# A change to a kernel

A Trainium2 kernel in raw Bass. Each change is traced through the code before it is run; then its result is given, and at the end why.

## The inputs

From the reference program:

~~~python
kernel_name = 'mk_cond_resid_d2_seqx_r8_f5f0dd'
_drawn_inputs = setup_inputs
def setup_inputs(seed: int=0):
    np.random.seed(seed)
    _w = jnp.asarray
    def _rec_inputs():
        import jax
        import jax.numpy as jnp
        _rk = jax.random.key(seed)
        x = -7.109e-05 + 0.9999 * jax.random.normal(jax.random.fold_in(_rk, 1), (64, 32, 512), jnp.float32)
        _lenS = 32 - jax.random.randint(jax.random.fold_in(_rk, 7), (64,), 0, max(1, 32 // 4) + 1, jnp.int32)
        _lenS2 = 32 - jax.random.randint(jax.random.fold_in(_rk, 8), (64,), 0, max(1, 32 // 4) + 1, jnp.int32)
        itok_B_0_15 = jax.random.randint(jax.random.fold_in(_rk, 11), (64,), 0, 16, jnp.int32)
        itok_B_0_2 = jax.random.randint(jax.random.fold_in(_rk, 12), (64,), 0, 3, jnp.int32)
        return (x, itok_B_0_15, itok_B_0_2)
    x, itok_B_0_15, itok_B_0_2 = _rec_inputs()
    def _L0_cond_setup():
        import jax, jax.numpy as jnp
        import numpy as np
        NUM_CONDITIONS = 16
        IN_CH = 32
        OUT_CH = 32
        B = 64
        T = 512
        key = jax.random.key(seed)
        k_x, k_w, k_c = jax.random.split(key, 3)
        x = jax.random.normal(k_x, (B, IN_CH, T), dtype=jnp.float32)
        bound = float(np.sqrt(6.0 / IN_CH))
        weights = jax.random.uniform(k_w, (NUM_CONDITIONS, IN_CH, OUT_CH), dtype=jnp.float32, minval=-bound, maxval=bound)
        condition = jax.random.randint(k_c, (B,), 0, NUM_CONDITIONS, dtype=jnp.int64)
        return {'x': x, 'weights': weights, 'condition': condition}
    _L0_cond_all = _L0_cond_setup()
    _L0_cond_in = {k: v for k, v in _L0_cond_all.items() if k in ('weights',)}
    del _L0_cond_all
    def _L1_cond_setup():
        import jax, jax.numpy as jnp
        import numpy as np
        B, S, D_IN, D_OUT = (4, 256, 512, 512)
        R, NUM_LABELERS = (32, 5)
        LORA_SCALING = 16 / 32
        key = jax.random.key(seed)
        k1, k2, k3, k4, k5 = jax.random.split(key, 5)
        x = jax.random.normal(k1, (B, S, D_IN), dtype=jnp.float32)
        labeler_index = jax.random.randint(k2, (B,), 0, NUM_LABELERS, dtype=jnp.int64)
        W = jax.random.normal(k3, (D_OUT, D_IN), dtype=jnp.float32) * 0.02
        lora_A = jax.random.normal(k4, (NUM_LABELERS, D_IN, R), dtype=jnp.float32) * 0.02
        lora_B_w = jax.random.normal(k5, (D_OUT, R), dtype=jnp.float32) * 0.02
        return {'x': x, 'labeler_index': labeler_index, 'W': W, 'lora_A': lora_A, 'lora_B_w': lora_B_w}
    _L1_cond_all = _L1_cond_setup()
    _L1_cond_in = {k: v for k, v in _L1_cond_all.items() if k in ('W', 'lora_A', 'lora_B_w')}
    del _L1_cond_all
    return {'x': x, 'itok_B_0_15': itok_B_0_15, 'itok_B_0_2': itok_B_0_2, 'L0_cond_weights': _L0_cond_in['weights'], 'L1_cond_W': _L1_cond_in['W'], 'L1_cond_lora_A': _L1_cond_in['lora_A'], 'L1_cond_lora_B_w': _L1_cond_in['lora_B_w']}
def setup_inputs(seed=0):
    import zlib
    import numpy as np
    out = dict(_drawn_inputs(seed))
    spreads = {}
    factors = {}
    for name, (base, spread) in spreads.items():
        noise = np.random.default_rng([zlib.crc32(name.encode()), seed]).standard_normal(out[name].shape)
        drawn = base * np.exp(spread * noise) if base else spread * noise
        out[name] = jnp.asarray(drawn.astype(out[name].dtype))
    for name, factor in factors.items():
        out[name] = (out[name] * factor).astype(out[name].dtype)
    return out
~~~

## The kernel

This version passes the check below.

~~~python
from contextlib import ExitStack
import concourse.bass as bass
from concourse import mybir
F32 = mybir.dt.float32
F32R = mybir.dt.float32r
I32 = mybir.dt.int32
ALU = mybir.AluOpType
COPY = mybir.ActivationFunctionType.Copy
P = 128
def conditioned_lora_kernel(nc, x, cond, label, W0, W, A, Bw, out):
    B, S, T = x.shape
    NL, _, R = A.shape
    O = W.shape[0]
    BT = P // S
    TILES = B // BT
    PAIRS = TILES // 2
    QUADS = TILES // 4
    QS = 4 * BT
    HS = QS // 2
    C = T // P
    OC = O // P
    Q = P // R
    WARM = 6
    H = O // 2
    LAST = TILES - 2
    W_ORDER = (1, 0, 3, 2)
    assert S == R == 32 and T == O == 512
    J = T // Q
    assert J == P and C == J // R and C == Q and OC == Q
    x_pair = x.rearrange("(k b) s (q j) -> k q s b j", b=2 * BT, q=Q)
    x_tile = x.rearrange("(k b) s t -> k (b s) t", b=BT)
    x_two = x.rearrange("(k u b) s t -> k (b s) u t", u=2, b=BT)
    out_tile = out.rearrange("(k b) s t -> k (b s) t", b=BT)
    A_cols = A.rearrange("l (p c) r -> p l (c r)", c=C)
    Bw_cols = Bw.rearrange("(p o) r -> p (o r)", o=OC)
    out_rows = out.rearrange("(k b) s t -> k s b t", b=BT)
    W0_rows = W0.rearrange("n c d -> (n c) d")
    with ExitStack() as ctx:
        def sb(name, shape, dt=F32):
            return ctx.enter_context(nc.sbuf_tensor(name, shape, dt))
        def ps(name, shape):
            return ctx.enter_context(nc.psum_tensor(name, shape, F32))
        def sem(name):
            return ctx.enter_context(nc.semaphore(name))
        warm = sb("warm", [P, P], F32R)
        ident = sb("ident", [P, P])
        fold_id = sb("fold_id", [P, R])
        p_num = sb("p_num", [P, 1])
        group = sb("group", [P, 1])
        row_of = sb("row_of", [P, 1])
        cond_i = sb("cond_i", [1, B], I32)
        label_i = sb("label_i", [1, B], I32)
        a_at = sb("a_at", [1, B], I32)
        cond_r = sb("cond_r", [1, B], F32R)
        ones_r = sb("ones_r", [1, P], F32R)
        cond_all = sb("cond_all", [P, B])
        w0_row = sb("w0_row", [P, TILES], I32)
        w_sb = sb("w_sb", [P, OC, T])
        a_sb = sb("a_sb", [P, NL * C * R])
        a_sel = sb("a_sel", [P, B, C * R])
        bw_sb = sb("bw_sb", [P, OC, R])
        bw_rep = sb("bw_rep", [P, OC, Q, R])
        b_stack = sb("b_stack", [P, O], F32R)
        m_hi = sb("m_hi", [P, C, O], F32R)
        m_lo = sb("m_lo", [P, C, O], F32R)
        w0_sel = sb("w0_sel", [P, TILES, S])
        x_rows = sb("x_rows", [P, 2, T])
        x_sb = sb("x_sb", [P, 2, 2, BT, J])
        xt = sb("xt", [P, 3, 2, C, P])
        xt_hi = sb("xt_hi", [P, 2, C, 2 * P], F32R)
        xt_lo = sb("xt_lo", [P, 2, C, 2 * P], F32R)
        mix = sb("mix", [P, 4, S])
        mix_last = sb("mix_last", [P, 2, S])
        xt_last = sb("xt_last", [P, 2, C, P])
        u_sb = sb("u_sb", [P, 4, O])
        low_rep = sb("low_rep", [P, 4, Q, R])
        low_stack = sb("low_stack", [P, 4 * P], F32R)
        y_sb = sb("y_sb", [P, QUADS - 1, BT, O])
        y_two = sb("y_two", [P, BT, H])
        y_last = sb("y_last", [P, 2, O])
        p_four = ps("p_y", [P, 4, O])
        p_y = [p_four[:, i] for i in range(4)]
        p_u = [ps(f"p_u{i}", [P, O]) for i in range(2)]
        p_low = ps("p_low", [P, O])
        p_fold = ps("p_fold", [P, O])
        s_cond_in = sem("s_cond_in")
        s_label_in = sem("s_label_in")
        s_bw_in = sem("s_bw_in")
        s_a_in = sem("s_a_in")
        s_w_in = [sem(f"s_w_in{i}") for i in range(OC)]
        s_rows_in = [sem(f"s_rows_in{i}") for i in range(2)]
        s_x_in = [sem(f"s_x_in{i}") for i in range(2)]
        s_w0_in = [sem(f"s_w0_in{i}") for i in range(QUADS)]
        s_last_in = sem("s_last_in")
        s_w0_last = sem("s_w0_last")
        s_y_out = sem("s_y_out")
        s_warm = sem("s_warm")
        s_pool = sem("s_pool")
        s_group = sem("s_group")
        s_ones = sem("s_ones")
        s_cond = sem("s_cond")
        s_cond_all = sem("s_cond_all")
        s_cond_sb = sem("s_cond_sb")
        s_row_of = sem("s_row_of")
        s_w0_row = sem("s_w0_row")
        s_a_at = sem("s_a_at")
        s_a_pool = sem("s_a_pool")
        s_a_act = sem("s_a_act")
        s_diag = sem("s_diag")
        s_diag_right = sem("s_diag_right")
        s_bw_rep = sem("s_bw_rep")
        s_bT = sem("s_bT")
        s_bhi = sem("s_bhi")
        s_blo = sem("s_blo")
        s_m = sem("s_m")
        s_mhi = sem("s_mhi")
        s_mlo = sem("s_mlo")
        s_rows_t = sem("s_rows_t")
        s_rows_xt = sem("s_rows_xt")
        s_xt = sem("s_xt")
        s_xhi = sem("s_xhi")
        s_xlo = sem("s_xlo")
        s_low = sem("s_low")
        s_low_rep = sem("s_low_rep")
        s_fold = sem("s_fold")
        s_stack = sem("s_stack")
        s_stack_lo = sem("s_stack_lo")
        s_u = sem("s_u")
        s_u_even = sem("s_u_even")
        s_u_odd = sem("s_u_odd")
        s_mix = sem("s_mix")
        s_y = sem("s_y")
        s_y_copied = sem("s_y_copied")
        s_two = sem("s_two")
        s_mix_last = sem("s_mix_last")
        s_last = sem("s_last")
        s_last_xt = sem("s_last_xt")
        s_y_even = sem("s_y_even")
        s_y_odd = sem("s_y_odd")
        left, right = slice(0, H), slice(H, O)
        halves = (left, right)
        blk = ctx.enter_context(nc.Block())
        @blk.sync
        def _(sp):
            def load(p, slot):
                for q in range(Q):
                    sp.dma_start(x_sb[R * q:R * (q + 1), slot].rearrange("s u b j -> s (u b) j"),
                                 x_pair[p, q]).then_inc(s_x_in[slot], 16)
            def store(k):
                sp.wait_ge(s_y_copied, BT * (k + 1))
                for j in range(4):
                    sp.dma_start(out_rows[4 * k + j], y_sb[S * j:S * (j + 1), k]).then_inc(s_y_out, 16)
            def load_next(p):
                sp.wait_ge(s_xt, 2 * (p - 2))
                load(p, p % 2)
            sp.dma_start(x_rows[:, 0], x_tile[0]).then_inc(s_rows_in[0], 16)
            for o in W_ORDER:
                sp.dma_start(w_sb[:, o], W[P * o:P * (o + 1), :]).then_inc(s_w_in[o], 16)
            sp.dma_start(x_rows[:, 1], x_tile[1]).then_inc(s_rows_in[1], 16)
            sp.dma_start(bw_sb[:].rearrange("p o r -> p (o r)"), Bw_cols).then_inc(s_bw_in, 16)
            load(1, 1)
            sp.dma_start(a_sb[:].rearrange("p (l n) -> p l n", l=NL), A_cols).then_inc(s_a_in, 16)
            load(2, 0)
            load_next(3)
            load_next(4)
            sp.wait_ge(s_rows_t, 2)
            sp.dma_start(x_rows[:], x_two[PAIRS - 1]).then_inc(s_last_in, 16)
            load_next(5)
            store(0)
            load_next(6)
            store(1)
            store(2)
            sp.wait_ge(s_two, BT)
            for j in range(4):
                sp.dma_start(out_rows[TILES - 4 + j // 2][:, :, halves[j % 2]],
                             y_two[S * j:S * (j + 1)]).then_inc(s_y_out, 16)
            sp.wait_ge(s_y_even, 1)
            sp.dma_start(out_tile[LAST], y_last[:, 0]).then_inc(s_y_out, 16)
            sp.wait_ge(s_y_odd, 1)
            sp.dma_start(out_tile[LAST + 1][:, left], y_last[:, 1, left]).then_inc(s_y_out, 16)
            sp.wait_ge(s_y_odd, 2)
            sp.dma_start(out_tile[LAST + 1][:, right], y_last[:, 1, right]).then_inc(s_y_out, 16)
            sp.wait_ge(s_y_out, 16 * (4 * (QUADS - 1) + 4 + 3))
        @blk.gpsimd
        def _(pool):
            nc.gpsimd.iota(p_num[:], pattern=[[0, 1]], base=0, channel_multiplier=1,
                           allow_small_or_imprecise_dtypes=True).then_inc(s_pool, 1)
            pool.wait_ge(s_pool, 1)
            nc.gpsimd.memset(ident[:], 0.0).then_inc(s_pool, 1)
            pool.wait_ge(s_pool, 2)
            nc.gpsimd.affine_select(out=ident[:], in_=ident[:], compare_op=ALU.not_equal, fill=1.0, base=0,
                                    pattern=[[-1, P]], channel_multiplier=1).then_inc(s_pool, 1)
            pool.wait_ge(s_pool, 3)
            nc.gpsimd.memset(fold_id[:], 0.0).then_inc(s_pool, 1)
            for j in range(Q):
                pool.wait_ge(s_pool, 4 + j)
                nc.gpsimd.affine_select(out=fold_id[:], in_=fold_id[:], compare_op=ALU.not_equal, fill=1.0,
                                        base=-R * j, pattern=[[-1, R]], channel_multiplier=1).then_inc(s_pool, 1)
            def positions(k):
                first = QS * k
                _, ats = nc.values_load_multi_w_load_instructions(
                    a_at[0:1, first:first + HS], engines=(mybir.EngineType.Pool,), min_val=0,
                    max_val=(NL - 1) * C * R,
                    skip_runtime_bounds_check_because="the label was clamped to 0..NL-1 on the chip")
                return ats
            pool.wait_ge(s_cond_in, 16)
            nc.gpsimd.tensor_copy(cond_r[:], cond_i[:]).then_inc(s_cond, 1)
            pool.wait_ge(s_label_in, 16)
            nc.gpsimd.tensor_scalar(label_i[:], label_i[:], 0, NL - 1, ALU.max, ALU.min).then_inc(s_a_at, 1)
            pool.wait_ge(s_a_at, 1)
            nc.gpsimd.tensor_scalar(a_at[:], label_i[:], C * R, None, ALU.mult).then_inc(s_a_at, 1)
            pool.wait_ge(s_a_at, 2)
            ats = positions(0)
            for o in W_ORDER[2:]:
                pool.wait_ge(s_w_in[o], 16)
                w_diag = w_sb[:, o, P * o:P * (o + 1)]
                nc.gpsimd.tensor_tensor(w_diag, w_diag, ident[:], ALU.add).then_inc(s_diag_right, 1)
            def gather(t):
                nc.gpsimd.indirect_dma_start(
                    out=w0_sel[:, t, :], out_offset=None, in_=W0_rows,
                    in_offset=bass.IndirectOffsetOnAxis(ap=w0_row[:, t:t + 1], axis=0),
                ).then_inc(s_w0_in[t // 4] if t < LAST else s_w0_last, 16)
            def select_a(k, ats):
                first = QS * k
                for i in range(HS):
                    nc.gpsimd.tensor_copy(a_sel[:, first + i], a_sb[:, bass.ds(ats[i], C * R)]).then_inc(s_a_pool, 1)
            def mix_of(k, n=4):
                pool.wait_ge(s_w0_in[k], 16 * n)
                if k:
                    pool.wait_ge(s_y, k)
                nc.gpsimd.tensor_tensor(mix[:, 0:n], w0_sel[:, 4 * k:4 * k + n],
                                        fold_id[:].unsqueeze(1).broadcast_to([P, n, S]), ALU.add).then_inc(s_mix, 1)
            def mix_of_last():
                pool.wait_ge(s_w0_last, 32)
                nc.gpsimd.tensor_tensor(mix_last[:], w0_sel[:, LAST:TILES],
                                        fold_id[:].unsqueeze(1).broadcast_to([P, 2, S]), ALU.add).then_inc(s_mix_last, 1)
            pool.wait_ge(s_group, BT)
            pool.wait_ge(s_row_of, 1)
            pool.wait_ge(s_cond_sb, 1)
            cond_v = cond_all[:].rearrange("p (k b) -> p b k", b=BT)
            for j in range(BT):
                quarter = slice(R * j, R * (j + 1))
                if j:
                    pool.wait_ge(s_w0_row, j)
                nc.gpsimd.tensor_scalar(w0_row[quarter], cond_v[quarter, j], float(S), row_of[quarter, 0:1],
                                        ALU.mult, ALU.add).then_inc(s_w0_row, 1)
            pool.wait_ge(s_w0_row, BT)
            for t in range(4):
                gather(t)
            pool.wait_ge(s_a_in, 16)
            select_a(0, ats)
            select_a(1, positions(1))
            mix_of(0)
            for t in range(4, 8):
                gather(t)
            for t in range(LAST, TILES):
                gather(t)
            select_a(2, positions(2))
            mix_of_last()
            mix_of(1)
            for t in range(8, 12):
                gather(t)
            select_a(3, positions(3))
            mix_of(2)
            for t in range(12, LAST):
                gather(t)
            mix_of(3, LAST - 12)
        @blk.scalar
        def _(act):
            act.dma_start(cond_i[:], cond.unsqueeze(0)).then_inc(s_cond_in, 16)
            act.dma_start(label_i[:], label.unsqueeze(0)).then_inc(s_label_in, 16)
            def split_rows(u, bank):
                act.wait_ge(s_rows_t, u + 1)
                nc.scalar.activation(xt_hi[:, 0, :, P * u:P * (u + 1)],
                                     bank[:].rearrange("p (c r) -> p c r", c=C), COPY).then_inc(s_xhi, 1)
            def split_x(t):
                slot, u = t // 2 % 2, t % 2
                if t < LAST:
                    act.wait_ge(s_xt, t - 1)
                else:
                    act.wait_ge(s_last_xt, u + 1)
                if t >= 4:
                    act.wait_ge(s_u, 2 * (t // 2) - 2)
                full = xt[:, t // 2 % 3, u] if t < LAST else xt_last[:, u]
                nc.scalar.activation(xt_hi[:, slot, :, P * u:P * (u + 1)], full, COPY).then_inc(s_xhi, 1)
            def copy_u(t, bank):
                act.wait_ge(s_u, t + 1)
                nc.scalar.activation(u_sb[:, t % 4], bank[:], COPY).then_inc(s_u_even, 1)
            def copy_y(k, i):
                act.wait_ge(s_y, k + 1)
                nc.scalar.activation(y_sb[:, k, i], p_y[i][:], COPY).then_inc(s_y_copied, 1)
            def split_m(k):
                o = W_ORDER[k]
                act.wait_ge(s_m, k + 1)
                nc.scalar.activation(m_hi[:, :, P * o:P * (o + 1)],
                                     p_y[k][:].rearrange("p (c o) -> p c o", c=C), COPY).then_inc(s_mhi, 1)
            def keep_rows(u, bank):
                act.wait_ge(s_xlo, u + 1)
                nc.scalar.activation(xt[:, 0, u], bank[:].rearrange("p (c r) -> p c r", c=C), COPY).then_inc(s_rows_xt, 1)
            def select_a(k):
                first = QS * k + HS
                if k == 0:
                    act.wait_ge(s_a_at, 2)
                    act.wait_ge(s_a_in, 16)
                _, ats = nc.values_load_multi_w_load_instructions(
                    a_at[0:1, first:first + HS], engines=(mybir.EngineType.Activation,), min_val=0,
                    max_val=(NL - 1) * C * R,
                    skip_runtime_bounds_check_because="the label was clamped to 0..NL-1 on the chip")
                for i in range(HS):
                    nc.scalar.activation(a_sel[:, first + i], a_sb[:, bass.ds(ats[i], C * R)], COPY).then_inc(s_a_act, 1)
            def stack_low(k):
                act.wait_ge(s_fold, k + 1)
                nc.scalar.activation(low_stack[:], p_fold[:], COPY).then_inc(s_stack, 1)
            split_rows(0, p_low)
            for k in range(OC):
                split_m(k)
            split_rows(1, p_fold)
            keep_rows(0, p_low)
            act.wait_ge(s_bw_in, 16)
            nc.scalar.activation(bw_rep[:], bw_sb[:].unsqueeze(2).broadcast_to([P, OC, Q, R]), COPY).then_inc(s_bw_rep, 1)
            keep_rows(1, p_fold)
            split_x(2)
            split_x(3)
            act.wait_ge(s_bT, 1)
            nc.scalar.activation(b_stack[:].rearrange("q (p o) -> q p o", o=OC),
                                 p_y[0][:].rearrange("q (o p) -> q p o", o=OC), COPY, scale=0.5).then_inc(s_bhi, 1)
            select_a(0)
            select_a(1)
            stack_low(0)
            copy_u(0, p_u[0])
            copy_u(2, p_y[2])
            split_x(4)
            split_x(5)
            for k in range(1, QUADS):
                split_x(4 * k + 2)
                split_x(4 * k + 3)
                stack_low(k)
                copy_y(k - 1, 0)
                copy_y(k - 1, 1)
                copy_u(4 * k, p_u[0])
                copy_y(k - 1, 2)
                copy_y(k - 1, 3)
                if k < QUADS - 1:
                    split_x(4 * k + 4)
                    split_x(4 * k + 5)
                    select_a(k + 1)
                if k < QUADS - 1:
                    copy_u(4 * k + 2, p_u[0])
            for i in range(2):
                act.wait_ge(s_y, QUADS)
                nc.scalar.activation(y_two[:, i], p_y[i][:, 0:H], COPY).then_inc(s_two, 1)
            act.wait_ge(s_u, LAST + 1)
            nc.scalar.activation(y_last[:, 0], p_u[0][:], COPY).then_inc(s_y_even, 1)
        @blk.vector
        def _(dve):
            def transpose_x(t):
                p, u = t // 2, t % 2
                slot = p % 2
                if u == 0:
                    dve.wait_ge(s_x_in[slot], 16 * Q * ((p + 1) // 2))
                    if p >= 3:
                        dve.wait_ge(s_xlo, 2 * p - 4)
                        dve.wait_ge(s_low, (p - 3) // 2 + 1)
                nc.vector.transpose(xt[:, p % 3, u].rearrange("p c (b s) -> p c b s", s=S),
                                    x_sb[:, slot, u].rearrange("p b (i c) -> p c b i", c=C)).then_inc(s_xt, 1)
            def transpose_last(u):
                dve.wait_ge(s_last, 1)
                nc.vector.transpose(xt_last[:, u].rearrange("p c (b s) -> p c b s", s=S),
                                    p_four[:, :, J * u:J * (u + 1)].rearrange("p b (i c) -> p c b i", c=C)
                                    ).then_inc(s_last_xt, 1)
            def split_rows(u, bank):
                dve.wait_ge(s_xhi, u + 1)
                cols = slice(P * u, P * (u + 1))
                nc.vector.tensor_tensor(xt_lo[:, 0, :, cols], bank[:].rearrange("p (c r) -> p c r", c=C),
                                        xt_hi[:, 0, :, cols].bitcast(F32), ALU.subtract).then_inc(s_xlo, 1)
            def split_x(t):
                slot, u = t // 2 % 2, t % 2
                dve.wait_ge(s_xhi, t + 1)
                cols = slice(P * u, P * (u + 1))
                full = xt[:, t // 2 % 3, u] if t < LAST else xt_last[:, u]
                nc.vector.tensor_tensor(xt_lo[:, slot, :, cols], full, xt_hi[:, slot, :, cols].bitcast(F32),
                                        ALU.subtract).then_inc(s_xlo, 1)
            def copy_u(t, bank):
                dve.wait_ge(s_u, t + 1)
                nc.vector.tensor_copy(u_sb[:, t % 4], bank[:]).then_inc(s_u_odd, 1)
            def copy_low(k):
                dve.wait_ge(s_low, k + 1)
                nc.vector.tensor_copy(low_rep[:], p_low[:, 0:4 * R].rearrange("p (u r) -> p u r", u=4).unsqueeze(2)
                                      .broadcast_to([P, 4, Q, R])).then_inc(s_low_rep, 1)
            def rest_of_low(k):
                dve.wait_ge(s_stack, k + 1)
                nc.vector.tensor_tensor(low_stack[2 * R:P], p_fold[2 * R:P], low_stack[2 * R:P].bitcast(F32),
                                        ALU.subtract).then_inc(s_stack_lo, 1)
            def diag_w(k):
                o = W_ORDER[k]
                dve.wait_ge(s_w_in[o], 16)
                w_diag = w_sb[:, o, P * o:P * (o + 1)]
                nc.vector.tensor_tensor(w_diag, w_diag, ident[:], ALU.add).then_inc(s_diag, 1)
            def split_m(k):
                o = W_ORDER[k]
                cols = slice(P * o, P * (o + 1))
                dve.wait_ge(s_mhi, k + 1)
                nc.vector.tensor_tensor(m_lo[:, :, cols], p_y[k][:].rearrange("p (c o) -> p c o", c=C),
                                        m_hi[:, :, cols].bitcast(F32), ALU.subtract).then_inc(s_mlo, 1)
            nc.vector.memset(warm[:].bitcast(F32), 1.0).then_inc(s_warm, 1)
            for j in range(BT):
                nc.vector.memset(group[R * j:R * (j + 1)], float(j)).then_inc(s_group, 1)
            dve.wait_ge(s_group, BT)
            dve.wait_ge(s_pool, 1)
            nc.vector.scalar_tensor_tensor(row_of[:], group[:], -float(R), p_num[:], ALU.mult,
                                           ALU.add).then_inc(s_row_of, 1)
            dve.wait_ge(s_warm, 1)
            nc.vector.tensor_copy(ones_r[:], warm[0:1, :].bitcast(F32)).then_inc(s_ones, 1)
            dve.wait_ge(s_pool, 3)
            diag_w(0)
            diag_w(1)
            split_rows(0, p_low)
            split_m(0)
            dve.wait_ge(s_cond_all, 1)
            nc.vector.tensor_copy(cond_all[:], p_fold[:, 0:B]).then_inc(s_cond_sb, 1)
            split_m(1)
            split_m(2)
            split_m(3)
            split_rows(1, p_fold)
            transpose_x(2)
            transpose_x(3)
            split_x(2)
            split_x(3)
            dve.wait_ge(s_bhi, 1)
            for j in (1, 3):
                at = slice(R * j, R * (j + 1))
                nc.vector.scalar_tensor_tensor(b_stack[at].rearrange("q (p o) -> q p o", o=OC),
                                               p_y[0][at].rearrange("q (o p) -> q p o", o=OC), 0.5,
                                               b_stack[at].bitcast(F32).rearrange("q (p o) -> q p o", o=OC),
                                               ALU.mult, ALU.subtract).then_inc(s_blo, 1)
            transpose_x(4)
            transpose_x(5)
            copy_low(0)
            transpose_x(6)
            rest_of_low(0)
            transpose_x(7)
            copy_u(1, p_u[1])
            copy_u(3, p_y[3])
            for k in range(1, QUADS):
                t = 4 * k
                more = k < QUADS - 1
                if t + 4 == LAST - 2:
                    transpose_last(0)
                    transpose_last(1)
                copy_low(k)
                if k == 1:
                    split_x(4)
                    split_x(5)
                if more:
                    transpose_x(t + 4)
                rest_of_low(k)
                split_x(t + 2)
                split_x(t + 3)
                if more:
                    transpose_x(t + 5)
                copy_u(t + 1, p_u[1])
                if more:
                    split_x(t + 4)
                    split_x(t + 5)
                    if t + 6 < LAST:
                        transpose_x(t + 6)
                        transpose_x(t + 7)
                    copy_u(t + 3, p_u[1])
            for i in range(2, BT):
                dve.wait_ge(s_y, QUADS)
                nc.vector.tensor_copy(y_two[:, i], p_y[i][:, 0:H]).then_inc(s_two, 1)
            dve.wait_ge(s_u, LAST + 2)
            nc.vector.tensor_copy(y_last[:, 1, left], p_u[1][:, left]).then_inc(s_y_odd, 1)
            dve.wait_ge(s_u, LAST + 3)
            nc.vector.tensor_copy(y_last[:, 1, right], p_low[:, right]).then_inc(s_y_odd, 1)
        @blk.tensor
        def _(pe):
            mm = nc.tensor.matmul
            def xt_of(t):
                return xt[:, t // 2 % 3, t % 2] if t < LAST else xt_last[:, t % 2]
            def low_group(k, tiles):
                for u in tiles:
                    t = 4 * k + u
                    if u == 0:
                        pe.wait_ge(s_a_pool, HS * (k + 1))
                    if u == 2:
                        pe.wait_ge(s_a_act, HS * (k + 1))
                    if t < 2:
                        pe.wait_ge(s_rows_xt, t + 1)
                    elif t < LAST:
                        pe.wait_ge(s_xt, t - 1)
                    else:
                        pe.wait_ge(s_last_xt, t - LAST + 1)
                    for c in range(C):
                        for b in range(BT):
                            last = mm(p_low[S * b:S * (b + 1), R * u:R * (u + 1)],
                                      xt_of(t)[:, c, S * b:S * (b + 1)],
                                      a_sel[:, BT * t + b, R * c:R * (c + 1)], start=(c == 0), stop=(c == C - 1))
                if u == 3:
                    last.then_inc(s_low, 1)
            def spread_low(k):
                pe.wait_ge(s_low_rep, k + 1)
                for u in range(4):
                    last = mm(p_fold[:, P * u:P * (u + 1)], low_rep[:, u], ident[:], start=(u == 0), stop=(u == 3),
                              is_transpose=True)
                last.then_inc(s_fold, 1)
            def main_tile(bank, slot, u, cols=slice(0, O), half=None, chunks=range(C)):
                to = bank[:, cols]
                rows = slice(P * u, P * (u + 1))
                if half is not None:
                    pe.wait_ge(s_mlo, 2 * half + 2)
                for c in chunks:
                    mm(to, xt_hi[:, slot, c, rows], m_hi[:, c, cols], start=(c == 0 and half != 1), stop=False)
                    mm(to, xt_hi[:, slot, c, rows], m_lo[:, c, cols], start=False, stop=False)
                    mm(to, xt_lo[:, slot, c, rows], m_hi[:, c, cols], start=False, stop=False)
            def delta_tile(bank, u, cols=slice(0, O)):
                mm(bank[:, cols], low_stack[:, P * u:P * (u + 1)], b_stack[:, cols],
                   start=False, stop=True).then_inc(s_u, 1)
            def mix_product(to, cols, i, j, tile, at):
                return mm(to[S * j:S * (j + 1), cols], mix[S * i:S * (i + 1), tile], u_sb[S * i:S * (i + 1), tile, at],
                          start=True, stop=True)
            def mix_quad():
                for i in range(BT):
                    for j in range(4):
                        last = mix_product(p_y[i], slice(0, O), i, j, j, slice(0, O))
                last.then_inc(s_y, 1)
            def mix_two():
                for i in range(BT):
                    for j in range(4):
                        last = mix_product(p_y[i], left, i, j, j // 2, halves[j % 2])
                last.then_inc(s_y, 1)
            def mix_rows_of_last():
                pe.wait_ge(s_last_in, 16)
                pe.wait_ge(s_mix_last, 1)
                for u in range(2):
                    for i in range(BT):
                        for j in range(4):
                            last = mm(p_y[i][S * j:S * (j + 1), J * u:J * (u + 1)], mix_last[S * i:S * (i + 1), u],
                                      x_rows[S * i:S * (i + 1), u, J * j:J * (j + 1)], start=True, stop=True)
                last.then_inc(s_last, 1)
            def transpose_w(k):
                rows_t = w_sb[:, W_ORDER[k]].rearrange("p (t c) -> p c t", c=C)
                for c in range(C):
                    last = mm(p_y[k][:, P * c:P * (c + 1)], rows_t[:, c], ident[:], start=(c == 0), stop=(c == C - 1),
                              is_transpose=True)
                last.then_inc(s_m, 1)
            def transpose_rows(u, bank):
                pe.wait_ge(s_rows_in[u], 16)
                rows_t = x_rows[:, u].rearrange("p (t c) -> p c t", c=C)
                for c in range(C):
                    last = mm(bank[:, P * c:P * (c + 1)], rows_t[:, c], ident[:], start=(c == 0), stop=(c == C - 1),
                              is_transpose=True)
                last.then_inc(s_rows_t, 1)
            def transpose_b(bank):
                pe.wait_ge(s_bw_rep, 1)
                for o in range(OC):
                    last = mm(bank[:, P * o:P * (o + 1)], bw_rep[:, o], ident[:],
                              start=(o == 0), stop=(o == OC - 1), is_transpose=True)
                last.then_inc(s_bT, 1)
            pe.wait_ge(s_warm, 1)
            for i in range(WARM):
                mm(p_low[:], warm[:], warm[:].unsqueeze(1).broadcast_to([P, 4, P]), start=True, stop=True)
            pe.wait_ge(s_pool, 3)
            transpose_rows(0, p_low)
            pe.wait_ge(s_diag, 1)
            transpose_w(0)
            pe.wait_ge(s_cond, 1)
            pe.wait_ge(s_ones, 1)
            mm(p_fold[:, 0:B], ones_r[:], cond_r[:], start=True, stop=True).then_inc(s_cond_all, 1)
            pe.wait_ge(s_diag, 2)
            transpose_w(1)
            pe.wait_ge(s_diag_right, 1)
            transpose_w(2)
            pe.wait_ge(s_diag_right, 2)
            transpose_w(3)
            pe.wait_ge(s_xlo, 1)
            main_tile(p_u[0], 0, 0, left, half=0, chunks=(0, 1))
            pe.wait_ge(s_cond_sb, 1)
            transpose_rows(1, p_fold)
            main_tile(p_u[0], 0, 0, left, half=0, chunks=(2, 3))
            main_tile(p_u[0], 0, 0, right, half=1)
            pe.wait_ge(s_xlo, 2)
            main_tile(p_u[1], 0, 1, left, half=0)
            transpose_b(p_y[0])
            main_tile(p_u[1], 0, 1, right, half=1)
            pe.wait_ge(s_xlo, 3)
            main_tile(p_y[2], 1, 0)
            low_group(0, range(4))
            pe.wait_ge(s_xlo, 4)
            main_tile(p_y[3], 1, 1, chunks=(0,))
            spread_low(0)
            main_tile(p_y[3], 1, 1, chunks=(1, 2, 3))
            low_group(1, (0, 1))
            pe.wait_ge(s_bhi, 1)
            pe.wait_ge(s_blo, 2)
            pe.wait_ge(s_stack_lo, 1)
            delta_tile(p_u[0], 0)
            delta_tile(p_u[1], 1)
            delta_tile(p_y[2], 2)
            delta_tile(p_y[3], 3)
            def begin_quad(k):
                if k > 1:
                    pe.wait_ge(s_y_copied, BT * (k - 1))
                if 4 * k + 4 == LAST - 2:
                    mix_rows_of_last()
                low_group(k, (2, 3))
                pe.wait_ge(s_u_even, 2 * k)
                pe.wait_ge(s_u_odd, 2 * k)
                pe.wait_ge(s_mix, k)
                if 4 * k + 4 == LAST - 2:
                    pe.wait_ge(s_last_xt, 2)
                mix_quad()
                spread_low(k)
                pe.wait_ge(s_xlo, 4 * k + 1)
                main_tile(p_u[0], 0, 0)
                pe.wait_ge(s_stack_lo, k + 1)
                delta_tile(p_u[0], 0)
                pe.wait_ge(s_xlo, 4 * k + 2)
                main_tile(p_u[1], 0, 1)
                delta_tile(p_u[1], 1)
                pe.wait_ge(s_u_even, 2 * k + 1)
                pe.wait_ge(s_xlo, 4 * k + 3)
            for k in range(1, QUADS - 1):
                begin_quad(k)
                main_tile(p_u[0], 1, 0)
                delta_tile(p_u[0], 2)
                low_group(k + 1, (0, 1))
                pe.wait_ge(s_u_odd, 2 * k + 1)
                pe.wait_ge(s_xlo, 4 * k + 4)
                main_tile(p_u[1], 1, 1)
                delta_tile(p_u[1], 3)
            begin_quad(QUADS - 1)
            main_tile(p_u[0], 1, 0, chunks=(0, 1))
            pe.wait_ge(s_u_odd, TILES // 2 - 1)
            pe.wait_ge(s_mix, QUADS)
            pe.wait_ge(s_y_copied, BT * (QUADS - 1))
            mix_two()
            main_tile(p_u[0], 1, 0, chunks=(2, 3))
            delta_tile(p_u[0], 2)
            pe.wait_ge(s_xlo, TILES)
            main_tile(p_u[1], 1, 1, left)
            delta_tile(p_u[1], 3, left)
            main_tile(p_low, 1, 1, right)
            delta_tile(p_low, 3, right)
_INS = ["x", "itok_B_0_15", "itok_B_0_2", "L0_cond_weights", "L1_cond_W", "L1_cond_lora_A", "L1_cond_lora_B_w"]
def kernel(**inputs):
    import numpy as np
    import concourse.bacc as bacc
    from concourse.bass_utils import run_bass_kernel_spmd
    nc = bacc.Bacc("TRN2", target_bir_lowering=False, num_devices=1)
    arrays, args = {}, []
    for name in _INS:
        a = np.ascontiguousarray(inputs[name])
        arrays[f"in_{name}"] = a
        args.append(nc.dram_tensor(f"in_{name}", a.shape, mybir.dt.from_np(a.dtype), kind="ExternalInput").ap())
    shape = inputs["x"].shape
    out = nc.dram_tensor("out_0", shape, F32, kind="ExternalOutput").ap()
    conditioned_lora_kernel(nc, *args, out)
    r = run_bass_kernel_spmd(nc, [arrays], core_ids=[0])
    return r.results[0]["out_0"]
~~~

## The check

Each version is built for the chip and then run in the instruction-level simulator with its race detector on. The run must end, and the outputs must be finite and agree with the reference within bounds. A version can fail by a data race, a semaphore race, a deadlock, NaN or inf, wrong values, a read of memory that it has not written, or a refusal by the build. The simulator fills memory that was never written with NaN and refuses most reads of bytes that still belong to an earlier tile.

## Change 1, to the kernel above

~~~diff
--- before.py
+++ after.py
@@ -444,9 +444,6 @@
             for k in range(1, QUADS):
                 t = 4 * k
                 more = k < QUADS - 1
-                if t + 4 == LAST - 2:
-                    transpose_last(0)
-                    transpose_last(1)
                 copy_low(k)
                 if k == 1:
                     split_x(4)
@@ -465,6 +462,9 @@
                     if t + 6 < LAST:
                         transpose_x(t + 6)
                         transpose_x(t + 7)
+                    if k == 1:
+                        transpose_last(0)
+                        transpose_last(1)
                     copy_u(t + 3, p_u[1])
             for i in range(2, BT):
                 dve.wait_ge(s_y, QUADS)
@@ -532,6 +532,7 @@
             def mix_rows_of_last():
                 pe.wait_ge(s_last_in, 16)
                 pe.wait_ge(s_mix_last, 1)
+                pe.wait_ge(s_y_copied, BT)
                 for u in range(2):
                     for i in range(BT):
                         for j in range(4):
@@ -599,20 +600,20 @@
             delta_tile(p_y[2], 2)
             delta_tile(p_y[3], 3)
             def begin_quad(k):
-                if k > 1:
-                    pe.wait_ge(s_y_copied, BT * (k - 1))
-                if 4 * k + 4 == LAST - 2:
-                    mix_rows_of_last()
+                pe.wait_ge(s_u_even, 2 * k if k > 1 else 1)
+                pe.wait_ge(s_xlo, 4 * k + 1)
+                main_tile(p_u[0], 0, 0, chunks=(0,))
                 low_group(k, (2, 3))
                 pe.wait_ge(s_u_even, 2 * k)
                 pe.wait_ge(s_u_odd, 2 * k)
                 pe.wait_ge(s_mix, k)
-                if 4 * k + 4 == LAST - 2:
+                if k > 1:
+                    pe.wait_ge(s_y_copied, BT * (k - 1))
+                if k == 2:
                     pe.wait_ge(s_last_xt, 2)
                 mix_quad()
                 spread_low(k)
-                pe.wait_ge(s_xlo, 4 * k + 1)
-                main_tile(p_u[0], 0, 0)
+                main_tile(p_u[0], 0, 0, chunks=(1, 2, 3))
                 pe.wait_ge(s_stack_lo, k + 1)
                 delta_tile(p_u[0], 0)
                 pe.wait_ge(s_xlo, 4 * k + 2)
@@ -625,6 +626,8 @@
                 main_tile(p_u[0], 1, 0)
                 delta_tile(p_u[0], 2)
                 low_group(k + 1, (0, 1))
+                if k == 1:
+                    mix_rows_of_last()
                 pe.wait_ge(s_u_odd, 2 * k + 1)
                 pe.wait_ge(s_xlo, 4 * k + 4)
                 main_tile(p_u[1], 1, 1)
~~~

### Trace

1. The diff, hunk by hunk.
 - Vector, loop head: the guarded `transpose_last(0)`, `transpose_last(1)` (true at k=2, since LAST=14 and 4k+4=12) are removed. Touches `p_four`, `xt_last`, `s_last`, `s_last_xt`.
 - Vector, end of k=1: the same calls appear after `transpose_x(10)`, `transpose_x(11)` and before `copy_u(7, p_u[1])`.
 - Tensor, `mix_rows_of_last`: adds `pe.wait_ge(s_y_copied, BT)`, value 4. Touches banks `p_y[0..3]`.
 - Tensor, `begin_quad`: puts waits on `s_u_even` and `s_xlo` and chunk 0 of `main_tile(p_u[0], 0, 0)` ahead of `low_group(k, (2, 3))`. The `s_y_copied` wait moves to just before `mix_quad`, and the `s_last_xt` guard becomes k == 2. Chunks 1 to 3 stay after `spread_low(k)`.
 - Tensor, main loop: `mix_rows_of_last()` is called at k=1 after `low_group(2, (0, 1))`.

2. Constants: B=64, S=32, BT=4, TILES=16, QUADS=4, HS=8. `s_xlo` gains one per tile in order 0, 1, 2, ..., so value t+1 means that tile t is split. `s_low` gains one only under `if u == 3:`. `s_xt` starts with tile 2, so tile t gives t-1.

3. First moved transposes. Do they read the right bytes? `transpose_last` waits `dve.wait_ge(s_last, 1)`, whose increment ends `mix_rows_of_last`. On the tensor queue that call precedes `delta_tile(p_u[1], 3)`, which the following `copy_u(7)` needs, so the two queues agree on order there. The output `xt_last` has no earlier writer, and its readers wait on `s_last_xt`. This place closes.

4. Does `mix_rows_of_last` overwrite banks that are still in use? Its writes cover columns 0 to 255 of all four `p_y` banks, last filled by `mix_quad` of k=1. The readers are ScalarE's `copy_y(0, 0..3)`, each adding one to `s_y_copied`; the new wait for 4 covers all four. ScalarE reaches them after `stack_low(1)`, with `copy_u(4)` between, which needs `s_u >= 5` from `begin_quad(1)`. All of these precede the call. Its inputs are `x_rows` (waited by `s_last_in >= 16`) and `mix_last` (`s_mix_last >= 1`). `mix_quad` of k=2 then waits `s_last_xt >= 2` before rewriting the banks. The bank accesses are ordered.

5. Now `begin_quad(1)`, the first trip. The new opening is
 `pe.wait_ge(s_u_even, 2 * k if k > 1 else 1)`, i.e. 1, then
 `pe.wait_ge(s_xlo, 4 * k + 1)`, i.e. 5, then chunk 0, then `low_group(k, (2, 3))`.
 The first wait is met by `copy_u(0, p_u[0])` on ScalarE, the reader of the bank about to be restarted. `copy_u(2)` reads `p_y[2]`, so 1 is enough for `p_u[0]`.

6. Who raises `s_xlo` to 5? Tile 4 must be split by VectorE. Before its loop, VectorE calls `split_rows(0, p_low)`, `split_rows(1, p_fold)`, `split_x(2)`, `split_x(3)`: four increments, value 4. It then runs `transpose_x(4)`, `transpose_x(5)`, `copy_low(0)`, `transpose_x(6)`, `rest_of_low(0)`, `transpose_x(7)`, `copy_u(1)` and `copy_u(3)`. None touches `s_xlo`.

7. In the loop at k=1 the VectorE order is now `copy_low(1)`, then `if k == 1: split_x(4)`, `split_x(5)`. `copy_low(1)` opens with `dve.wait_ge(s_low, k + 1)`, value 2. The diff leaves this order untouched.

8. Who raises `s_low` to 2? `low_group(0, range(4))` gives 1. `low_group(1, (0, 1))`, issued before the four deltas, never reaches u == 3 and gives nothing. Only `low_group(1, (2, 3))` inside `begin_quad(1)` gives the second increment, and it now stands behind `s_xlo >= 5`.

9. This makes a cycle. TensorE waits for `s_xlo` 5 with the value at 4; VectorE waits for `s_low` 2 with the value at 1. Is there another source of either? `s_xlo` is incremented only in VectorE's two split functions, and `s_low` only in `low_group`. Each engine runs its own instruction stream, and a wait at the head of it holds what the program places after it. The Trainium skill describes TensorE as pulling only weight loads ahead, with MATMULs in program order, so no later low-rank matmul passes the blocked chunk. In the old order `low_group(1, (2, 3))` came first, gave `s_low` 2, released `copy_low(1)` and then `split_x(4)`; only after `spread_low(1)` was 5 asked for.

10. Is the stop reached, or does something fail sooner? The four deltas need `s_bhi`, `s_blo >= 2` and `s_stack_lo >= 1`, all from unchanged prologue code. VectorE's `transpose_x(6)` needs `s_xlo >= 2` and `s_low >= 1`, both available; `copy_u(1)` and `copy_u(3)` need `s_u` 2 and 4, given by the deltas. ScalarE passes `copy_u(0)` and `copy_u(2)`. Everything that executes before the two blocked waits keeps its old order and its old waits, so no new access comes into play earlier.

11. Other engines at that point: ScalarE can run `split_x(4)` to `split_x(7)` as their waits are met, then stops at `stack_low(1)`, which needs `s_fold >= 2` from `spread_low(1)`. Pool finishes `mix_of_last()` and waits in `mix_of(1)` for `s_y >= 1`. Sync stops at `store(0)` or before it. None of them can release the pair.

12. Remaining trips, briefly. At k=2 `s_xlo >= 9` needs tile 8, split in VectorE's k=1 body ahead of `copy_low(2)`; at k=3 the value 13 needs tile 12, split in the k=2 body. `s_u_even >= 4` and `>= 6` cover `copy_u(6)` and `copy_u(10)` from `p_u[0]`. The accumulation in `p_u[0]` starts only at c=0 and continues with chunks 1 to 3, while the low group writes `p_low` and the mixes write `p_y`, other banks. Those trips would be sound; only k=1 differs, because tiles 4 and 5 are split after `copy_low(1)`.

13. Weighing. The cycle of step 9 depends on no timing: it closes on every schedule at the first `begin_quad`, before any of the moved transposes or the moved mix runs. The forecast is a hang, with TensorE on `s_xlo >= 5` and VectorE on `s_low >= 2`.

Verdict before the run: it deadlocks (chance of passing: 2 in 100).

### Result

The version deadlocked.

~~~text
DeadlockException: Deadlock detected!
simulate(): machine quiescent with 21 timeline(s) still parked — deadlock:
  core 0 I-1181: parked on SemWait { wait: SyncWait { sync_type: semaphore, id: 144, ant_name: Some("s_xlo"), wait_mode: sem_ge_imm, wait_value: Some(5), wait_reg: None }, receive_overhead_ns: 29 }
  core 0 I-374: parked on SemWait { wait: SyncWait { sync_type: semaphore, id: 154, ant_name: Some("s_y"), wait_mode: sem_ge_imm, wait_value: Some(1), wait_reg: None }, receive_overhead_ns: 35 }
  core 0 I-619: parked on SemWait { wait: SyncWait { sync_type: semaphore, id: 147, ant_name: Some("s_fold"), wait_mode: sem_ge_imm, wait_value: Some(2), wait_reg: None }, receive_overhead_ns: 8 }
[cut]
~~~

## Trying a fix

Step 9 found this: I-1181's `s_xlo` 5 is its TensorE wait; I-619 (`s_fold` 2) and I-374 (`s_y` 1) are step 11's bystanders. The cut list likely holds `s_low` 2. Tiles 4 and 5 must be split before `copy_low(1)`, which keeps the early chunk.

~~~diff
--- before.py
+++ after.py
@@ -445,8 +445,8 @@
                 t = 4 * k
                 more = k < QUADS - 1
-                copy_low(k)
                 if k == 1:
                     split_x(4)
                     split_x(5)
+                copy_low(k)
                 if more:
                     transpose_x(t + 4)
~~~

`split_x(4)` and `split_x(5)` need only `s_xhi` 5 and 6, which ScalarE gives once `s_u` is 3 and the transposes are done. So `s_xlo` reaches 5 without `s_low` 2. Their `xt_lo` columns were last read before the first two deltas, which `copy_u(3)` has already awaited. The new risk is a fault in the moved mix, which never ran; its bank reads and rewrites are covered by `s_y_copied` and `s_last_xt`, so passing is likely. Chance of passing: 91 in 100.

The patched version passed the check.

The pass confirms, for the simulator, that the patch cures the deadlock; the patched version was not run on a chip. "Tiles 4 and 5 must be split" is too strong: the early chunk needs only `split_x(4)`. That the list holds `s_low` is an inference. `copy_low(1)` now follows both splits, which gives up its old place. For k=1, `low_group(1, (2, 3))` could instead precede the chunk, losing that part of the change. No run tested the moved mix alone.

## Why change 1 failed

A wait may stand ahead of a piece of work only if the increment it awaits does not depend, directly or through any queue, on that work. The rule comes from the code. Before the change, the queue order of `begin_quad(1)` protected these lines: the low-rank group came ahead of the wait on the split. A chip would hang too (not run): the Trainium skill's page on debugging hangs names an unsatisfiable set of semaphore waits as a cause.

The trace in hindsight. The forecast was right, and steps 6 to 9 decided it. "None touches `s_xlo`" in step 6 holds only for increments: `transpose_x(6)` waits on `s_xlo`, as step 10 says. Step 3's "its readers wait on `s_last_xt`" is not true of VectorE: its `split_x(14)` and `split_x(15)` wait on `s_xhi`, which ScalarE raises after its own waits on `s_last_xt`, so the finding stands. The message confirms the waits that steps 9 and 11 gave to TensorE, Pool and ScalarE. The pass of the patched version agrees, for the simulator, with the findings of steps 3, 4 and 12 on the moved transposes, the bank reuse and the later trips, since all those lines stand unchanged in it.

To carry over. When a wait on one engine is moved ahead of work that another engine needs, find the instruction that raises the awaited count and read what its own queue waits for before it, following each of those waits back in turn, on the first loop trip separately from the rest.
